# A change to a kernel

A Trainium2 kernel in raw Bass. Each change is traced through the code before it is run; then its result is given, and at the end why.

## The inputs

From the reference program:

~~~python
kernel_name = 'mk_audio_tower_d1_tok_audfeat256_r4_a5d4a3'
~~~

The reference program's inputs, by name, type and shape:

~~~text
x: float32 [64, 750, 64]
L0_tok_A_log: float32 [3, 64, 64]
L0_tok_D: float32 [3, 64]
L0_tok_W_dbc: float32 [3, 129, 64]
L0_tok_W_dt: float32 [3, 64, 1]
L0_tok_b_dt: float32 [3, 64]
L0_attn_W1: float32 [128, 64]
L0_attn_b1: float32 [128]
L0_attn_W_ih: float32 [192, 128]
L0_attn_b_ih: float32 [192]
L0_attn_W_hh: float32 [192, 64]
L0_attn_b_hh: float32 [192]
L0_ffn_router_w: float32 [8, 64]
L0_ffn_w1: float32 [8, 64, 64]
L0_ffn_b1: float32 [8, 64]
L0_ffn_w2: float32 [8, 64, 64]
L0_ffn_b2: float32 [8, 64]
~~~

## The kernel

This version passes the check below. Parts that the changes do not touch are left out, as marked.

~~~python
import concourse.bass as bass
from concourse import mybir
from contextlib import ExitStack
FP32 = mybir.dt.float32
BF16 = mybir.dt.bfloat16
ALU = mybir.AluOpType
ACT = mybir.ActivationFunctionType
HALF = 64
PAIRS = 32
T = 5
COLS = T * PAIRS
SEQ = [750, 375, 187]
CHUNKS = [-(-s // T) for s in SEQ]
FIRST = [0, CHUNKS[0], CHUNKS[0] + CHUNKS[1]]
TOTAL = sum(CHUNKS)
# ... lines 16 to 26 stand in the diff
    ctx = ExitStack()
    with ctx:
        def sb(name, shape, dt=FP32):
            return ctx.enter_context(nc.sbuf_tensor(name, shape, dt))
        def ps(name, shape):
# ... lines 32 to 56 stand in the diff
        sel = sb("sel", [128, 128], BF16)
# ... lines 58 to 72 stand in the diff
            for l in range(3):
                a, b = FIRST[l] + 2, FIRST[l] + CHUNKS[l] - 4
                if l == 2:
                    b -= 1
                n = (b - a + 1) // 3
                out.append(("loop", a, n))
                nxt = FIRST[l + 1] + 2 if l < 2 else TOTAL + 2
                out += [("one", p) for p in range(a + 3 * n, nxt)]
            return out
# ... lines 82 to 90 left out
                    _, a, n = item
                    with eng.Fori(0, n) as i:
                        turn[0] = i
                        for j in range(3):
                            period(i * 3 + (a + j), (a + j) % 3, layers(a + j), a + j)
        def wait(eng, s, value, least):
            if least > 0:
                eng.wait_ge(s, value)
        def snap(eng, v):
# ... lines 100 to 123 stand in the diff
                wait(sp, S["s_dd"], used, c0 - 2)
                sp.dma_start(xin[k][:], xT[bass.ds(at_c, 1), :, :].rearrange("c p n -> (c p) n")).then_inc(s_xt[k], 16)
            def load_y(c, c0, l):
                n, n0 = c - FIRST[l], c0 - FIRST[l]
                chunks = min(2, CHUNKS[l - 1] - 2 * n0)
                at_row, at_x = snap(sp, n * (2 * COLS)), snap(sp, n * 2)
                stored = snap(sp, (n * 2 + (FIRST[l - 1] + chunks)) * 80)
                x_stored = snap(sp, (n * 2 + chunks) * 16)
                used = snap(sp, c - FIRST[1])
                wait(sp, S["s_xs"], used, c0 - FIRST[1])
                sp.wait_ge(s_y[0], stored)
                sp.wait_ge(s_y[1], stored)
                if l == 2:
                    sp.wait_ge(S["s_x1s"], x_stored)
                rows = y_dram[l - 1].rearrange("t p f -> (t p) f")
                sp.dma_start(yld[:, 0:chunks * YT // 2, :],
                             rows[bass.ds(at_row, chunks * COLS), :].rearrange("(i r) f -> r i f", r=YROWS)).then_inc(S["s_yl"], 16)
                sp.dma_start(xprev[:, 0:chunks, :],
                             x_dram[l - 1][bass.ds(at_x, chunks), :, :].rearrange("c p n -> p c n")).then_inc(S["s_xp"], 16)
            def store_x(c, c0, l):
                at_c, there = snap(sp, c - FIRST[l]), snap(sp, c - (FIRST[1] - 1))
                sp.wait_ge(S["s_xin"], there)
                sp.dma_start(x_dram[l][bass.ds(at_c, 1), :, :].rearrange("c p n -> (c p) n"), xin[c0 % 3][:]).then_inc(S["s_x1s"], 16)
# ... lines 147 to 164 stand in the diff
                l = ls[3]
                if ls[4] == 0:
                    load_x(p + 3, p0 + 3, (p0 + 3) % 3)
                if ls[4]:
                    load_y(p + 3, p0 + 3, ls[4])
                if l is not None and l > 0:
                    store_x(c, c0, l)
                if l is not None:
# ... lines 173 to 199 stand in the diff
                        wait(pool, S["s_h"], p * SLOTS + (s - 1), p0 * SLOTS + s - 1)
                        nc.gpsimd.tensor_tensor(now, now, before, ALU.mult).then_inc(S["s_u"], 1)
# ... lines 202 to 215 stand in the diff
                for s in range(SLOTS):
                    t, es = s // 2, slice(32 * (s % 2), 32 * (s % 2) + 32)
                    if ls[1] is not None:
                        n = p * SLOTS + (s + 1)
                        dve.wait_ge(S["s_dxb"], n)
                        if s == 0:
# ... lines 222 to 237 stand in the diff
                        pairs = xprev[:].rearrange("p v (t n) -> p (v t) n", t=T)
                        nc.vector.tensor_tensor(xin[k][:].rearrange("p (t n) -> p t n", t=T), pairs[:, 0:2 * T:2, :], pairs[:, 1:2 * T:2, :],
# ... lines 240 to 342 stand in the diff
                            if s < SLOTS - 1 and ls[1] is not None:
                                dx_broadcast(p, p0, k, s + 1)
# ... lines 345 to 401 stand in the diff
GC = SEQ[2] // GS
GN = GS * PAIRS
NTOK = SEQ[2] * PAIRS
GROUP = 512
NG = -(-NTOK // GROUP)
TOK = NG * GROUP
TILES = GROUP // 128
PIECE_AT = (0, 2, 4, 6, 8, 9)
PIECES = len(PIECE_AT)
SEQS = 2 * PAIRS
E8 = 8
EPS = 1e-5
def tail(nc, io):
    ctx = ExitStack()
    with ctx:
        def sb(name, shape, dt=FP32):
            return ctx.enter_context(nc.sbuf_tensor(name, shape, dt))
        def ps(name, shape):
            return ctx.enter_context(nc.psum_tensor(name, shape, FP32))
        def sem(name):
            return ctx.enter_context(nc.semaphore(name))
        hT = sb("hT", [128, TOK])
        xT = sb("xnT", [128, TOK])
# ... lines 425 to 436 left out
        zt = sb("gzt", [HALF, SEQS])
# ... lines 438 to 446 left out
        ident = sb("tident", [128, 128])
        ones = sb("ones64", [128, 128])
        dsk = sb("tdsk", [128, 3])
# ... lines 450 to 458 left out
        NT = NG * TILES * 2
# ... lines 460 to 465 left out
        r3 = sb("r3v", [128, NT])
        he = [sb(f"he{k}", [128, 4, GROUP]) for k in range(2)]
        pd = [sb(f"pd{k}", [128, E8, HALF]) for k in range(2)]
        rd = [sb(f"rd{k}", [128, HALF]) for k in range(2)]
        ob = [sb(f"ob{k}", [128, TILES, 128]) for k in range(2)]
        bank = [ps(f"bank{k}", [128, 512]) for k in range(8)]
        names = ("t_c t_z t_w t_y0 t_y1 t_tr t_h t_mean t_xc t_sq t_var t_sd t_rs t_xn t_h1 t_gel t_gxm t_gx t_pg t_pn t_rz t_gz t_rh t_rn t_nt t_hc t_b3 t_br "
                 "t_nb t_hs t_h4 t2_mean t2_xc t2_sq t2_var t2_sd t2_rs t2_xn t_rt t_cp t_lg t_q t_ex t_e1 t_eg t_ps t_pm t_rd t_ob t_o0 t_o1").split()
# ... lines 474 to 480 stand in the diff
                body(1, 1, 1)
                start = 2
            with eng.Fori(start // 2, n // 2) as j:
                for u in range(2):
                    body(j * 2 + u, u, start + u)
            if n % 2:
                body(n - 1, 0, n - 1)
        def skewed(eng, n, first, second):
            first(0, 0, 0)
            def both(i, k, i0):
# ... lines 491 to 494 left out
        def wait(eng, s, value, least):
            if least > 0:
                eng.wait_ge(S[s], value)
        def cols(i, n=GROUP, off=0):
            return bass.ds(i * n + off, n)
        @block.sync
        def _(sp):
            n = 0
            def load(dst, src):
                nonlocal n
                n += 1
                sp.dma_start(dst, src).then_inc(S["t_c"], 16)
            for b in range(2):
# ... lines 508 to 514 stand in the diff
            load(b1[:], io["b1"])
            load(wih[:], io["WihT"])
            load(ident[:], io["ident"])
            load(ones[:], io["ones64"])
            load(eb1[:], io["eb1"])
# ... lines 520 to 526 stand in the diff
                load(ew2[h, :, h], io["ew2"][b])
                load(w1t[h, b, :], io["W1T"])
                load(rw[h, b, :], io["rwT"])
                load(ew1[h, b, :, :], io["ew1"])
            assert n == NLOAD, n
            sp.wait_ge(S["t_b3"], 5)
            sp.dma_start(eb2r[:], eb2p[:]).then_inc(S["t_br"], 16)
            def load_y(i, k, i0, rows=GROUP):
                at, used = (i * GROUP, i - 1) if isinstance(i, int) else (sp.snap(i * GROUP), sp.snap(i - 1))
                wait(sp, "t_tr", used, i0 - 1)
                full = rows // 128
                sp.dma_start(yl[k][:, 0:full, :], yrows[bass.ds(at, full * 128), :].rearrange("(k r) f -> r k f", r=128)).then_inc(S[f"t_y{k}"], 16)
# ... lines 539 to 545 left out
            def out(i, k, i0):
                at = i * GROUP if isinstance(i, int) else sp.snap(i * GROUP)
                done = (i + 1) * (2 * TILES) if isinstance(i, int) else sp.snap((i + 1) * (2 * TILES))
                sp.wait_ge(S["t_ob"], done)
                sp.dma_start(io["out"][bass.ds(at, GROUP), :].rearrange("(k r) f -> r k f", r=128), ob[k][:]).then_inc(S[f"t_o{k}"], 16)
# ... lines 551 to 555 left out
        def _(pool):
# ... lines 557 to 560 left out
            nc.gpsimd.memset(hT[:, CHUNKS[2] * COLS:TOK], 0.0).then_inc(S["t_z"], 1)
            nc.gpsimd.memset(eps[:], EPS).then_inc(S["t_z"], 1)
            def add_state(i, k, i0):
                pool.wait_ge(S["t_hc"], i * 2 + 2)
                nc.gpsimd.tensor_tensor(hT[:, cols(i, GN)], hx[:].rearrange("p s n -> p (s n)"), hT[:, cols(i, GN)], ALU.add).then_inc(S["t_h4"], 1)
            run2(pool, GC, add_state)
            def copy(i, k, i0):
                pool.wait_ge(S["t2_xn"], i + 1)
                wait(pool, "t_ps", (i - 1) * 8, i0 - 1)
                nc.gpsimd.tensor_tensor(hcp[k][:], hT[:, cols(i)], xT[:, cols(i)], ALU.add).then_inc(S["t_cp"], 1)
            run2(pool, NG, copy)
        @block.vector
        def _(dve):
            dve.wait_ge(S["t_c"], NC_)
            dve.wait_ge(S["t_z"], 6)
            nc.vector.tensor_scalar(whh[:, 0:128], whh[:, 0:128], 0.5, None, ALU.mult).then_inc(S["t_w"], 1)
            nc.vector.tensor_scalar(whh[:, 128:192], whh[:, 128:192], 0.25, None, ALU.mult).then_inc(S["t_w"], 1)
            nc.vector.tensor_tensor(brz[:, 0:1], brz[:, 0:1], brz[:, 1:2], ALU.add).then_inc(S["t_w"], 1)
            nc.vector.tensor_scalar(bn[:, 1:2], bn[:, 1:2], 0.5, None, ALU.mult).then_inc(S["t_w"], 1)
            for v in range(3):
                nc.vector.tensor_copy(eb2p[:, v, :], eb2[:]).then_inc(S["t_b3"], 1)
                if v < 2:
                    dve.wait_ge(S["t_b3"], 2 * v + 1)
                    nc.vector.tensor_tensor(eb2[:], eb2[:], eb2p[:, v, :], ALU.subtract).then_inc(S["t_b3"], 1)
                    dve.wait_ge(S["t_b3"], 2 * v + 2)
            dve.wait_ge(S["t_w"], 4)
            nc.vector.tensor_copy(cn[:], bn[:, 1:2].broadcast_to([HALF, SEQS])).then_inc(S["t_w"], 1)
            nc.vector.memset(hs[1][:, GS - 1, :], 0.0).then_inc(S["t_w"], 1)
            def skip(i, k, i0):
                dve.wait_ge(S["t_tr"], i + 1)
                nc.vector.scalar_tensor_tensor(hT[:, cols(i)], hT[:, cols(i)], dsk[:, 2:3], bank[k][:],
                                               ALU.mult, ALU.add).then_inc(S["t_h"], 1)
            def center(pre):
                def body(i, k, i0):
                    dve.wait_ge(S[pre + "_mean"], i + 1)
                    nc.vector.tensor_tensor(xT[:, cols(i)], hT[:, cols(i)], bank[2 + k][:], ALU.subtract).then_inc(S[pre + "_xc"], 1)
                return body
            def scale(pre):
                def body(i, k, i0):
# ... lines 600 to 602 left out
                    nc.vector.tensor_tensor(xT[:, cols(i)], xT[:, cols(i)], sd[k][:], ALU.mult).then_inc(S[pre + "_xn"], 1)
# ... lines 604 to 615 left out
            def gru(i, k, i0):
                for s in range(GS):
                    m = i * GS + s
                    n_ps = bank[6 + (s + k) % 2][0:HALF, 0:SEQS]
                    before = hs[k][:, s - 1, :] if s else hs[1 - k][:, GS - 1, :]
                    dve.wait_ge(S["t_rz"], m + 1)
                    dve.wait_ge(S["t_pn"], m + 1)
                    nc.vector.scalar_tensor_tensor(nt[:], rt[:], 1.0, n_ps, ALU.add, ALU.mult).then_inc(S["t_rh"], 1)
                    dve.wait_ge(S["t_rh"], m + 1)
                    nc.vector.tensor_tensor(nt[:], nt[:], gn[k][:, s, :], ALU.add).then_inc(S["t_rn"], 1)
                    wait(dve, "t_hs", m, i0 * GS + s)
                    dve.wait_ge(S["t_gz"], m + 1)
                    nc.vector.scalar_tensor_tensor(za[:], zt[:], 1.0, before, ALU.add, ALU.mult).then_inc(S["t_q"], 1)
                    dve.wait_ge(S["t_nt"], m + 1)
                    nc.vector.scalar_tensor_tensor(nb[:], zt[:], 1.0, nt[:], ALU.subtract, ALU.mult).then_inc(S["t_nb"], 1)
                    dve.wait_ge(S["t_nb"], m + 1)
                    dve.wait_ge(S["t_q"], m + 1)
                    if s == 0:
                        wait(dve, "t_hc", (i - 1) * 2, (i0 - 1) * 2)
                    nc.vector.scalar_tensor_tensor(hs[k][:, s, :], za[:], 0.5, nb[:], ALU.mult, ALU.subtract).then_inc(S["t_hs"], 1)
# ... lines 636 to 652 left out
            nc.vector.tensor_tensor(pr[:], lg[:], bc(r1), ALU.subtract).then_inc(S["t_lg"], 1)
# ... lines 654 to 693 left out
        def _(act):
# ... lines 695 to 708 left out
            def norm(pre):
                square(pre)(0, 0, 0)
                def both(i, k, i0):
# ... lines 712 to 718 left out
            def gates(i, k, i0, piece):
# ... lines 720 to 723 left out
                else:
# ... lines 725 to 727 left out
                    rows, out, bias = (128, grz[k], brz) if piece < 4 else (HALF, gn[k], bn)
# ... lines 729 to 757 left out
            def experts(i, k, i0):
                for b in range(2):
                    for m in range(4):
# ... lines 761 to 764 left out
                        nc.scalar.activation(he[b][:, m, :], bank[m % 2][:], ACT.Gelu, bias=eb1[:, m:m + 1]).then_inc(S["t_eg"], 1)
            run2(act, NG, experts)
        @block.tensor
        def _(pe):
            pe.wait_ge(S["t_c"], NC_)
            pe.wait_ge(S["t_z"], 6)
            def transpose_y(i, k, i0):
                pe.wait_ge(S[f"t_y{k}"], (i - k) * 8 + (32 if i0 == NG - 1 else 16))
                wait(pe, "t_h", i - 1, i0 - 1)
                for t in range(TILES):
                    last = nc.tensor.transpose(bank[k][:, t * 128:(t + 1) * 128], yl[k][:, t, :], ident[:])
                last.then_inc(S["t_tr"], 1)
            def mean(pre, i, k, i0):
                if pre == "t":
                    pe.wait_ge(S["t_h"], i + 1)
                wait(pe, pre + "_xc", i - 1, i0 - 1)
                nc.tensor.matmul(bank[2 + k][:], ones[:], hT[:, cols(i)], start=True, stop=True).then_inc(S[pre + "_mean"], 1)
            def var(pre, i, k, i0):
                pe.wait_ge(S[pre + "_sq"], i + 1)
                wait(pe, pre + "_sd", i - 1, i0 - 1)
# ... lines 785 to 796 left out
            def both(i, k, i0):
# ... lines 798 to 806 left out
            def inputs(i, k, i0, piece):
                if piece < 2:
                    wait(pe, "t_gel", i * 2, i0 * 2)
                    nc.tensor.matmul(bank[piece][:, 0:GN], w1t[:, piece, :], xT[:, cols(i, GN)], start=True, stop=True).then_inc(S["t_h1"], 1)
                else:
                    if piece == 2:
                        pe.wait_ge(S["t_gel"], i * 2 + 2)
                    before = (-1, 0, 1, 2)[piece - 2]
                    wait(pe, "t_gx", i * 4 + before, i0 * 4 + before)
                    g, b = slice(0, 128) if piece < 4 else slice(128, 192), piece % 2
                    last = nc.tensor.matmul(bank[4 + b][0:128 if piece < 4 else HALF, 0:GN], wih[:, g], hg[b][:], start=True, stop=True)
                    last.then_inc(S["t_gxm"], 1)
            for piece in range(PIECES):
                inputs(0, 0, 0, piece)
            def gru(i, k, i0, more=True):
                for s in range(GS):
# ... lines 823 to 825 left out
                    before = hs[k][:, s - 1, :] if s else hs[1 - k][:, GS - 1, :]
                    if s == 0:
                        pe.wait_ge(S["t_gx"], i * 4 + 4)
                    wait(pe, "t_gz", m - 1, m0 - 1)
                    wait(pe, "t_rh", m - 1, m0 - 1)
                    nc.tensor.matmul(g_ps, ident[:], grz[k][:, s, :], start=True, stop=False)
                    nc.tensor.matmul(n_ps, ident[0:HALF, 0:HALF], cn[:], start=True, stop=False)
                    wait(pe, "t_hs", m, m0)
                    nc.tensor.matmul(g_ps, whh[:, 0:128], before, start=False, stop=True).then_inc(S["t_pg"], 1)
                    nc.tensor.matmul(n_ps, whh[:, 128:192], before, start=False, stop=True).then_inc(S["t_pn"], 1)
# ... lines 836 to 843 left out
            for n in range(NT // 2):
                last = nc.tensor.matmul(bank[4 + n // (NT // 4)][:, n % (NT // 4) * 2 * E8:(n % (NT // 4) + 1) * 2 * E8], xT[:, n * 128:(n + 1) * 128],
                                        rw[:].rearrange("p b e -> p (b e)"), start=True, stop=True)
            last.then_inc(S["t_rt"], 1)
            def up(i, b, m, i0):
                n, n0 = i * 8 + (b * 4 + m), i0 * 8 + b * 4 + m
                wait(pe, "t_eg", n - 1, n0 - 1)
                nc.tensor.matmul(bank[m % 2][:], ew1[:, b, m, :], xT[:, cols(i)], start=True, stop=True).then_inc(S["t_e1"], 1)
            def down_one(i, k, b, j, i0):
# ... lines 853 to 857 left out
                wait(pe, "t_ob", n - 1, n0 - 1)
# ... lines 859 to 862 left out
                for m in range(4):
                    last = nc.tensor.matmul(bank[4 + v][:, m * 128:(m + 1) * 128], he[b][:, m, j * 128:(j + 1) * 128], ew2[:, m, :], start=False, stop=(m == 3))
                last.then_inc(S["t_ps"], 1)
# ... lines 866 to 879 left out
def program(nc, io):
    io["y2"] = nc.dram_tensor("y2", [CHUNKS[2] * T, PAIRS, 128], FP32, kind="Internal").ap()
    io["x2"] = nc.dram_tensor("x2", [CHUNKS[2], 128, COLS], FP32, kind="Internal").ap()
    ssm(nc, io)
    tail(nc, io)
def kernel(**inputs):
    import numpy as np
    import ml_dtypes
    import concourse.bacc as bacc
    from concourse.bass_utils import run_bass_kernel_spmd
    inp = {k: np.asarray(v) for k, v in inputs.items()}
    c0 = CHUNKS[0]
# ... lines 892 to 912 stand in the diff
        "WihT": lay(inp["L0_attn_W_ih"].T),
        "bih": lay(inp["L0_attn_b_ih"].reshape(3, HALF, 1)),
        "WhhT": lay(inp["L0_attn_W_hh"].T),
        "bhh": lay(inp["L0_attn_b_hh"].reshape(3, HALF, 1)),
        "ones64": mean,
        "ew1": lay(inp["L0_ffn_w1"].transpose(1, 0, 2).reshape(HALF, 4, 128)),
        "eb1": lay(inp["L0_ffn_b1"].reshape(4, 128).T),
        "ew2": lay(inp["L0_ffn_w2"].reshape(4, 2, HALF, HALF).transpose(1, 2, 0, 3)),
# ... lines 921 to 923 left out
        "down": np.tile(np.arange(8, 0, -1, dtype=f), (128, 1)),
    }
    nc = bacc.Bacc("TRN2", target_bir_lowering=False, num_devices=1)
    io = {k: nc.dram_tensor(k + "_in", a.shape, mybir.dt.from_np(a.dtype), kind="ExternalInput").ap() for k, a in arrays.items()}
    io["out"] = nc.dram_tensor("out", (TOK, 128), FP32, kind="ExternalOutput").ap()
# ... lines 929 to 932 left out
~~~

## The check

Each version is built for the chip and then run in the instruction-level simulator with its race detector on. The run must end, and the outputs must be finite and agree with the reference within bounds. A version can fail by a data race, a semaphore race, a deadlock, NaN or inf, wrong values, a read of memory that it has not written, or a refusal by the build. The simulator fills memory that was never written with NaN and refuses most reads of bytes that still belong to an earlier tile.

## Change 1, to the kernel above

~~~diff
--- before.py
+++ after.py
@@ -16,11 +16,16 @@
 SLOTS = 2 * T
 YROWS = 80
 YT = 2 * COLS // YROWS
-STEPS = HALF // 2
-SPARE = slice(2 * COLS, 3 * COLS)
-Z_STEP, B_STEP, C_STEP, P0_STEP, P1_STEP, TR_STEP = 2, 3, 1, 13, 17, 30
-DX_STEPS = (0, 4, 7, 10, 13, 17, 20, 23, 26, 29)
-Y_STEPS = (5, 12, 19, 26)
+GROUPS = [(q, (0, 3, 6, 9, 12, 14)[m], (3, 3, 3, 3, 2, 2)[m]) for m in range(6) for q in range(4)]
+STEPS = len(GROUPS)
+LIMB9 = range(9)
+YG = 4
+C_STEP, Z_STEP, YQ_STEP, TR_STEP = 0, 2, 19, 23
+CZ_STEP, ZA_STEP, ZL_STEP, P0_STEP, P1_STEP = 1, 3, 4, 10, 14
+DX_STEPS = (0, 2, 4, 7, 9, 11, 14, 16, 18, 21)
+Y_STEPS = (1, 3, 6, 8, 12, 14, 17, 19)
+EV_STEPS = (5, 10, 16, 21)
+DL_SLOT, R1_SLOT, P2_SLOT = 2, 4, 5
 def layer_of(g):
     return 2 if g >= FIRST[2] else 1 if g >= FIRST[1] else 0
 def ssm(nc, io):
@@ -32,25 +37,26 @@
             return ctx.enter_context(nc.psum_tensor(name, shape, FP32))
         def sem(name):
             return ctx.enter_context(nc.semaphore(name))
-        xT, AlogT, Dp, WT, Wr, Wdt, bdt, sel_d, id_d = (io[k] for k in ("xT", "AlogT", "D", "WT", "Wr", "Wdt", "bdt", "sel", "ident"))
+        xT, Alog, Dp, Wbd, Wdt, bdt, sel_d, id_d = (io[k] for k in ("xT", "Alog", "D", "Wbd", "Wdt", "bdt", "sel", "ident"))
         y_dram = [nc.dram_tensor(f"y{i}", [CHUNKS[i] * T, PAIRS, 128], FP32, kind="Internal").ap() for i in range(2)]
         y_dram.append(io["y2"])
         x_dram = [xT, nc.dram_tensor("x1", [CHUNKS[1], 128, COLS], FP32, kind="Internal").ap(), io["x2"]]
-        hb = [sb(f"h{k}", [128, HALF, T, PAIRS]) for k in range(3)]
+        hb = [sb(f"h{k}", [128, T, PAIRS, HALF]) for k in range(3)]
         row = [sb(f"row{k}", [128, 16, 2, COLS], BF16) for k in range(3)]
-        cz = [sb(f"cz{k}", [128, PAIRS, 32]) for k in range(3)]
+        al = sb("al", [128, 3, 16, 128], BF16)
+        cz = [sb(f"cz{k}", [128, PAIRS // 2, 2, 48]) for k in range(3)]
         xin = [sb(f"xin{k}", [128, COLS]) for k in range(3)]
         bt = [sb(f"bt{k}", [128, COLS]) for k in range(3)]
         zt = sb("zt", [128, COLS])
         rz = sb("rz", [128, COLS])
-        dd = sb("dd", [128, 2, COLS])
-        d3 = sb("d3", [128, 3, 2, COLS], BF16)
-        ysb = sb("ysb", [128, 8, T * HALF])
+        d3 = sb("d3", [128, 3, 2 * COLS], BF16)
+        ysb = sb("ysb", [128, YG, T * HALF])
         yld = sb("yld", [YROWS, YT, 128])
+        yq = sb("yq", [YROWS, YT, 4, 2, 16])
         xprev = sb("xprev", [128, 2, COLS])
-        wbd = sb("wbd", [128, 3, 3, 128])
-        wr = sb("wr", [128, 3])
-        at = sb("at", [128, 3, HALF])
+        wbd = sb("wbd", [128, 9, 128])
+        at = sb("at", [HALF, 3 * HALF])
+        as3 = sb("as3", [HALF, 3, 3, HALF], BF16)
         dsk = sb("dsk", [128, 3])
         wdt = sb("wdt", [128, 3])
         bd = sb("bd", [128, 3])
@@ -58,15 +64,20 @@
         ident = sb("ident", [128, 128])
         psX = ps("psX", [128, 2, 32, PAIRS])
         psD = [ps(f"psD{k}", [128, 512]) for k in range(2)]
-        psC = [ps(f"psC{k}", [128, 512]) for k in range(2)]
+        psC = ps("psC", [128, 512])
+        psS = ps("psS", [128, 512])
+        zone, bone, cone = slice(0, COLS), slice(COLS, 2 * COLS), slice(2 * COLS, 3 * COLS)
+        both = slice(0, 2 * COLS)
         S = {n: sem(n) for n in (
-            "s_const s_wz s_wd s_wrep s_ea s_at s_xt0 s_xt1 s_xt2 s_yl s_xp s_tr s_xo s_xs s_xin s_x1s s_rb s_za s_rz s_zl s_bt s_dl s_dd s_p0 "
-            "s_r1 s_bb s_p1 s_p2 s_row0 s_row1 s_row2 s_cp s_cz s_db s_exp s_dxb s_m s_u s_h s_c s_ev s_y0 s_y1 s_psz").split()}
+            "s_const s_w0 s_ea s_at s_as s_al s_xt0 s_xt1 s_xt2 s_yl s_yq s_xp s_tr s_xo s_xs s_xin s_x1s s_zb s_za s_rz s_zl s_bt s_dl s_dd s_p0 "
+            "s_r1 s_p1 s_p2 s_row0 s_row1 s_row2 s_cp s_cz s_db s_exp s_dxb s_m s_u s_h s_c s_ev s_y0 s_y1").split()}
         s_row = [S["s_row0"], S["s_row1"], S["s_row2"]]
         s_xt = [S["s_xt0"], S["s_xt1"], S["s_xt2"]]
         s_y = [S["s_y0"], S["s_y1"]]
         block = ctx.enter_context(nc.Block())
-        N_CONST = 10
+        NCONST = 7 * 16
+        ZEROED = 7
+        ROWS = 9 * 16
         turn = [0]
         def plan():
             out = [("one", p) for p in (-3, -2, -1, 0, 1)]
@@ -100,24 +111,19 @@
             return v if isinstance(v, int) else eng.snap(v)
         def thirds(c, c0):
             return turn[0] + (c0 // 3 + 1)
-        def y_step(i):
-            return Y_STEPS[i // 8]
         @block.sync
         def _(sp):
-            for b in range(2):
-                h = slice(b * 64, b * 64 + 64)
-                sp.dma_start(at[h, :, :], AlogT.rearrange("l n e -> n l e")).then_inc(S["s_const"], 16)
-                sp.dma_start(wr[h, :], Wr).then_inc(S["s_const"], 16)
-                sp.dma_start(dsk[h, :], Dp).then_inc(S["s_const"], 16)
-                sp.dma_start(wdt[h, :], Wdt).then_inc(S["s_const"], 16)
-                sp.dma_start(bd[h, :], bdt).then_inc(S["s_const"], 16)
+            sp.dma_start(at[:], Alog.rearrange("e l n -> e (l n)")).then_inc(S["s_const"], 16)
+            sp.dma_start(wbd[:], Wbd).then_inc(S["s_const"], 16)
+            sp.dma_start(dsk[:], Dp).then_inc(S["s_const"], 16)
+            sp.dma_start(wdt[:], Wdt).then_inc(S["s_const"], 16)
+            sp.dma_start(bd[:], bdt).then_inc(S["s_const"], 16)
             sp.dma_start(sel[:], sel_d).then_inc(S["s_const"], 16)
             sp.dma_start(ident[:], id_d).then_inc(S["s_const"], 16)
-            sp.wait_ge(S["s_wz"], 1)
-            for b in range(2):
-                h = slice(b * 64, b * 64 + 64)
-                for l in range(3):
-                    sp.dma_start(wbd[h, l, 1:3, h], WT[l, :, 1:129].rearrange("k (v n) -> k v n", v=2)).then_inc(S["s_wd"], 16)
+            def limbs_of_A(l):
+                for c in LIMB9:
+                    for b in range(2):
+                        sp.dma_start(al[16 * b + c:128:32, l, :, 64 * b:64 * b + 64], as3[:, l, c % 3, :]).then_inc(S["s_al"], 16)
             def load_x(c, c0, k):
                 at_c, used = snap(sp, c), snap(sp, c - 2)
                 wait(sp, S["s_cp"], used, c0 - 2)
@@ -147,18 +153,23 @@
             def rows_out(c, c0):
                 k = c0 % 3
                 sp.wait_ge(S["s_p2"], c + 1)
-                for b in range(2):
-                    for s in range(3):
-                        sp.dma_start(row[k][3 * b + s:128:32, :, :, :],
-                                     d3[b * 64:b * 64 + 64, s, :, :]).then_inc(s_row[k], 16)
+                for r in LIMB9:
+                    if r % 3 == 0:
+                        sp.dma_start(row[k][r:128:16, :, :, :], d3[:, r // 3, :]).then_inc(s_row[k], 16)
+                    else:
+                        sp.dma_start(row[k][r:128:16, :, 0, :], d3[:, r // 3, zone]).then_inc(s_row[k], 16)
             def store_y(c, c0, half, l):
-                at_t, there = [snap(sp, (c - FIRST[l]) * T + t) for t in range(T)], snap(sp, c * 8 + (4 * half + 4))
+                at_t, there = [snap(sp, (c - FIRST[l]) * T + t) for t in range(T)], snap(sp, c * YG + (2 * half + 2))
                 sp.wait_ge(S["s_ev"], there)
                 for t in range(T):
                     dst = y_dram[l][bass.ds(at_t[t], 1), 16 * half:16 * half + 16, :]
-                    sp.dma_start(dst.rearrange("t (g j) (b e) -> (j t b) g e", j=4, b=2),
-                                 ysb[t:128:16, 4 * half:4 * half + 4, t * HALF:(t + 1) * HALF]).then_inc(s_y[half], 16)
+                    sp.dma_start(dst.rearrange("t (g j h) (b e) -> (t j h b) g e", j=4, h=2, b=2),
+                                 ysb[t:128:8, 2 * half:2 * half + 2, t * HALF:(t + 1) * HALF]).then_inc(s_y[half], 16)
             def period(p, k, ls, p0):
+                if p0 == -3:
+                    sp.wait_ge(S["s_w0"], ZEROED)
+                    sp.wait_ge(S["s_as"], 5)
+                    limbs_of_A(0)
                 if 2 <= p0:
                     store_y(p - 2, p0 - 2, 1, layer_of(p0 - 2))
                 c, c0 = p + 2, p0 + 2
@@ -173,27 +184,33 @@
                     rows_out(c, c0)
                 if ls[0] is not None:
                     store_y(p - 1, p0 - 1, 0, ls[0])
+                if p0 == 0:
+                    limbs_of_A(1)
+                    limbs_of_A(2)
             run(sp, period)
             for h in range(2):
                 sp.wait_ge(s_y[h], 80 * TOTAL)
             sp.wait_ge(S["s_x1s"], 16 * (CHUNKS[1] + CHUNKS[2]))
         @block.gpsimd
         def _(pool):
-            nc.gpsimd.memset(wbd[:], 0.0).then_inc(S["s_wz"], 1)
+            nc.gpsimd.memset(al[:], 0.0).then_inc(S["s_w0"], 1)
             for k in range(3):
-                nc.gpsimd.memset(cz[k][:], 0.0).then_inc(S["s_psz"], 1)
+                nc.gpsimd.memset(row[k][:], 0.0).then_inc(S["s_w0"], 1)
+            for k in range(3):
+                nc.gpsimd.memset(cz[k][:], 0.0).then_inc(S["s_w0"], 1)
             def period(p, k, ls, p0):
                 l = ls[1]
                 if l is None:
                     return
                 for s in range(SLOTS):
                     t, es = s // 2, slice(32 * (s % 2), 32 * (s % 2) + 32)
-                    now = hb[k][:, es, t, :]
+                    now = hb[k][:, t, :, es]
                     if t == 0:
-                        pool.wait_ge(S["s_exp"], p * 64 + 32 * (s + 1))
-                        before = hb[(k + 2) % 3][:, es, T - 1, :]
+                        before = hb[(k + 2) % 3][:, T - 1, :, es]
                     else:
-                        before = hb[k][:, es, t - 1, :]
+                        before = hb[k][:, t - 1, :, es]
+                    if s == 0:
+                        pool.wait_ge(S["s_exp"], p * STEPS + STEPS)
                     if t == 0 and p0 in FIRST:
                         nc.gpsimd.memset(now, 0.0).then_inc(S["s_u"], 1)
                     else:
@@ -202,14 +219,19 @@
             run(pool, period)
         @block.vector
         def _(dve):
-            dve.wait_ge(S["s_const"], 16 * 12)
-            dve.wait_ge(S["s_wz"], 1)
-            for b in range(2):
-                h = slice(b * 64, b * 64 + 64)
-                for l in range(3):
-                    nc.vector.tensor_copy(wbd[h, l, 0, h], wr[h, l:l + 1].broadcast_to([64, 64])).then_inc(S["s_wrep"], 1)
             dve.wait_ge(S["s_ea"], 1)
             nc.vector.tensor_scalar(at[:], at[:], -1.0, None, ALU.mult).then_inc(S["s_at"], 1)
+            dve.wait_ge(S["s_at"], 1)
+            atv = at[:].rearrange("e (l n) -> e l n", l=3)
+            nc.vector.tensor_copy(as3[:, :, 0, :], atv).then_inc(S["s_as"], 1)
+            dve.wait_ge(S["s_as"], 1)
+            nc.vector.tensor_tensor(atv, atv, as3[:, :, 0, :], ALU.subtract).then_inc(S["s_as"], 1)
+            dve.wait_ge(S["s_as"], 2)
+            nc.vector.tensor_copy(as3[:, :, 1, :], atv).then_inc(S["s_as"], 1)
+            dve.wait_ge(S["s_as"], 3)
+            nc.vector.tensor_tensor(atv, atv, as3[:, :, 1, :], ALU.subtract).then_inc(S["s_as"], 1)
+            dve.wait_ge(S["s_as"], 4)
+            nc.vector.tensor_copy(as3[:, :, 2, :], atv).then_inc(S["s_as"], 1)
             def period(p, k, ls, p0):
                 c, c0, l2 = p + 2, p0 + 2, ls[3]
                 kx = c0 % 3
@@ -222,16 +244,16 @@
                             dve.wait_ge(S["s_bt"], p + 1)
                         b_t = bt[k][:, t * PAIRS:(t + 1) * PAIRS].unsqueeze(1).broadcast_to([128, 32, PAIRS])
                         nc.vector.tensor_tensor(psX[:, s % 2], psX[:, s % 2], b_t, ALU.mult).then_inc(S["s_m"], 1)
-                        now = hb[k][:, es, t, :]
+                        now = hb[k][:, t, :, es]
                         dve.wait_ge(S["s_m"], n)
                         dve.wait_ge(S["s_u"], n)
-                        nc.vector.tensor_tensor(now, now, psX[:, s % 2], ALU.add).then_inc(S["s_h"], 1)
-                    if s == 9 and ls[4]:
+                        nc.vector.tensor_tensor(now, now, psX[:, s % 2].rearrange("p e n -> p n e"), ALU.add).then_inc(S["s_h"], 1)
+                    if s == SLOTS - 1 and ls[4]:
                         l4, n4, c4 = ls[4], p + (3 - FIRST[1]), p0 + 3 - FIRST[1]
                         dve.wait_ge(S["s_tr"], n4 + 1)
                         dve.wait_ge(S["s_xp"], (n4 + 1) * 16)
                         nc.vector.scalar_tensor_tensor(xprev[:].rearrange("p v n -> p (v n)"), xprev[:].rearrange("p v n -> p (v n)"), dsk[:, l4 - 1:l4],
-                                                       psC[0][:, 0:2 * COLS], ALU.mult, ALU.add).then_inc(S["s_xo"], 1)
+                                                       psS[:, both], ALU.mult, ALU.add).then_inc(S["s_xo"], 1)
                         dve.wait_ge(S["s_xo"], n4 + 1)
                         dve.wait_ge(S["s_cp"], p + 1)
                         wait(dve, S["s_x1s"], (n4 - 2) * 16, (c4 - 2) * 16)
@@ -240,103 +262,104 @@
                                                 ALU.add).then_inc(S["s_xs"], 1)
                     if l2 is None:
                         continue
-                    if s == 3:
+                    if s == DL_SLOT:
                         dve.wait_ge(S["s_zl"], c + 1)
                         dve.wait_ge(S["s_rz"], c + 1)
-                        wait(dve, S["s_p2"], c, c0)
-                        nc.vector.tensor_tensor(dd[:, 0, :], zt[:], rz[:], ALU.add).then_inc(S["s_dl"], 1)
+                        nc.vector.tensor_tensor(psS[:, zone], psS[:, zone], rz[:], ALU.add).then_inc(S["s_dl"], 1)
                         dve.wait_ge(S["s_dl"], c + 1)
-                        nc.vector.tensor_tensor(dd[:, 1, :], dd[:, 0, :], xin[kx][:], ALU.mult).then_inc(S["s_dd"], 1)
-                    if s == 4:
+                        dve.wait_ge(S["s_bt"], c + 1)
+                        nc.vector.tensor_tensor(psS[:, bone], psS[:, zone], xin[kx][:], ALU.mult).then_inc(S["s_dd"], 1)
+                    if s == R1_SLOT:
                         dve.wait_ge(S["s_p0"], c + 1)
-                        nc.vector.tensor_tensor(dd[:], dd[:], d3[:, 0], ALU.subtract).then_inc(S["s_r1"], 1)
-                    if s == 5:
+                        nc.vector.tensor_tensor(psS[:, both], psS[:, both], d3[:, 0], ALU.subtract).then_inc(S["s_r1"], 1)
+                    if s == P2_SLOT:
                         dve.wait_ge(S["s_p1"], c + 1)
-                        nc.vector.tensor_tensor(d3[:, 2], dd[:], d3[:, 1], ALU.subtract).then_inc(S["s_p2"], 1)
+                        nc.vector.tensor_tensor(d3[:, 2], psS[:, both], d3[:, 1], ALU.subtract).then_inc(S["s_p2"], 1)
             run(dve, period)
         @block.scalar
         def _(act):
             act.preload_act_table_set("natural_log_exp_and_others")
-            act.wait_ge(S["s_const"], 16 * 12)
+            act.wait_ge(S["s_const"], NCONST)
             nc.scalar.activation(at[:], at[:], ACT.Exp).then_inc(S["s_ea"], 1)
-            act.wait_ge(S["s_at"], 1)
             def period(p, k, ls, p0):
                 c, c0, l2 = p + 2, p0 + 2, ls[3]
                 kx = c0 % 3
                 ke = (k + 1) % 3
-                for i in range(STEPS):
+                for i, (q, j, ne) in enumerate(GROUPS):
                     if i == 0 and l2:
                         act.wait_ge(S["s_xs"], c - (FIRST[1] - 1))
                         nc.scalar.activation(xin[kx][:], xin[kx][:], ACT.Copy, scale=0.5).then_inc(S["s_xin"], 1)
                     if i == 0 and ls[2] is not None:
-                        wait(act, S["s_c"], (p - 1) * 8, (p0 - 1) * 8)
+                        wait(act, S["s_c"], (p - 1) * YG, (p0 - 1) * YG)
                         wait(act, S["s_u"], (p - 1) * SLOTS + 2, (p0 - 1) * SLOTS + 2)
-                    if i == Z_STEP and l2 is not None:
+                    if i == CZ_STEP and ls[1] is not None:
+                        act.wait_ge(S["s_cp"], p + 1)
+                        if p0 < 3:
+                            act.wait_ge(S["s_w0"], ZEROED)
+                        for b in range(2):
+                            h = slice(b * 64, b * 64 + 64)
+                            nc.scalar.activation(cz[k][h, :, :, 8 * b:8 * b + T], psS[h, cone].rearrange("p (t m h) -> p m h t", t=T, h=2),
+                                                 ACT.Copy).then_inc(S["s_cz"], 1)
+                    if i == ZA_STEP and l2 is not None:
+                        act.wait_ge(S["s_zb"], c + 1)
                         wait(act, S["s_dl"], c, c0)
-                        act.wait_ge(S["s_rb"], c + 1)
-                        z = psD[i % 2][:, SPARE]
+                        z = psS[:, zone]
                         nc.scalar.activation(zt[:], z, ACT.Abs, bias=bd[:, l2:l2 + 1], scale=wdt[:, l2:l2 + 1]).then_inc(S["s_za"], 1)
                         nc.scalar.activation(rz[:], z, ACT.Relu, bias=bd[:, l2:l2 + 1], scale=wdt[:, l2:l2 + 1]).then_inc(S["s_rz"], 1)
-                    if i == B_STEP and l2 is not None:
+                        wait(act, S["s_m"], (c - 2) * SLOTS, (c0 - 2) * SLOTS)
+                        nc.scalar.activation(bt[kx][:], psS[:, bone], ACT.Copy).then_inc(S["s_bt"], 1)
                         act.wait_ge(S["s_za"], c * 2 + 1)
                         nc.scalar.activation(zt[:], zt[:], ACT.Exp, scale=-1.0).then_inc(S["s_za"], 1)
-                        act.wait_ge(S["s_bb"], c + 1)
-                        wait(act, S["s_m"], (c - 2) * SLOTS, (c0 - 2) * SLOTS)
-                        nc.scalar.activation(bt[kx][:], psD[i % 2][:, SPARE], ACT.Copy).then_inc(S["s_bt"], 1)
-                    if i == B_STEP + 1 and l2 is not None:
+                    if i == ZL_STEP and l2 is not None:
                         act.wait_ge(S["s_za"], c * 2 + 2)
-                        nc.scalar.activation(zt[:], zt[:], ACT.Ln, bias=1.0).then_inc(S["s_zl"], 1)
-                    if i == C_STEP and ls[1] is not None:
-                        act.wait_ge(S["s_cp"], p + 1)
-                        for b in range(2):
-                            h = slice(b * 64, b * 64 + 64)
-                            nc.scalar.activation(cz[k][h, :, 16 * b:16 * b + T], psD[i % 2][h, SPARE].rearrange("p (t n) -> p n t", t=T),
-                                                 ACT.Copy).then_inc(S["s_cz"], 1)
+                        act.wait_ge(S["s_rz"], c + 1)
+                        nc.scalar.activation(psS[:, zone], zt[:], ACT.Ln, bias=1.0).then_inc(S["s_zl"], 1)
                     if i == P0_STEP and l2 is not None:
                         act.wait_ge(S["s_dd"], c + 1)
                         if c0 > 0:
-                            act.wait_ge(s_row[(c0 - 1) % 3], thirds(c - 1, c0 - 1) * 96)
-                        nc.scalar.activation(d3[:, 0], dd[:], ACT.Copy).then_inc(S["s_p0"], 1)
+                            act.wait_ge(s_row[(c0 - 1) % 3], thirds(c - 1, c0 - 1) * ROWS)
+                        nc.scalar.activation(d3[:, 0], psS[:, both], ACT.Copy).then_inc(S["s_p0"], 1)
                     if i == P1_STEP and l2 is not None:
                         act.wait_ge(S["s_r1"], c + 1)
-                        nc.scalar.activation(d3[:, 1], dd[:], ACT.Copy).then_inc(S["s_p1"], 1)
+                        nc.scalar.activation(d3[:, 1], psS[:, both], ACT.Copy).then_inc(S["s_p1"], 1)
+                    if i == YQ_STEP and ls[4]:
+                        n4 = p + (3 - FIRST[1])
+                        act.wait_ge(S["s_yl"], (n4 + 1) * 16)
+                        wait(act, S["s_tr"], n4, p0 + 3 - FIRST[1])
+                        for b in range(2):
+                            nc.scalar.activation(yq[:, :, :, b, :], yld[:, :, 64 * b:64 * b + 64].rearrange("r i (q e) -> r i q e", q=4),
+                                                 ACT.Copy).then_inc(S["s_yq"], 1)
+                    if ls[0] is not None and i in EV_STEPS:
+                        evac(p - 1, p0 - 1, EV_STEPS.index(i))
                     if ls[2] is not None:
                         act.wait_ge(S["s_db"], (p + 1) * STEPS + (i + 1))
-                        for e in (2 * i, 2 * i + 1):
-                            nc.scalar.activation(hb[ke][:, e], psD[i % 2][:, (e % 2) * COLS:(e % 2 + 1) * COLS].rearrange("p (t n) -> p t n", t=T),
-                                                 ACT.Exp, scale=at[:, ls[2], e:e + 1]).then_inc(S["s_exp"], 1)
-                    for g in range(8):
-                        if ls[0] is not None and i == y_step(4 * g + 3) + 1:
-                            evac(p - 1, p0 - 1, g)
+                        e0 = 16 * q + j
+                        nc.scalar.activation(hb[ke][:, :, :, e0:e0 + ne].rearrange("p t n e -> p e t n"),
+                                             psD[i % 2][:, 0:ne * COLS].rearrange("p (e t n) -> p e t n", e=ne, t=T),
+                                             ACT.Exp).then_inc(S["s_exp"], 1)
             def evac(c, c0, g):
-                act.wait_ge(S["s_c"], c * 8 + (g + 1))
-                if g % 4 == 0:
-                    wait(act, s_y[g // 4], c * 80, c0)
-                nc.scalar.activation(ysb[:, g, :], psC[g % 2][:, 0:T * HALF], ACT.Copy).then_inc(S["s_ev"], 1)
+                act.wait_ge(S["s_c"], c * YG + (g + 1))
+                if g % 2 == 0:
+                    wait(act, s_y[g // 2], c * 80, c0)
+                nc.scalar.activation(ysb[:, g, :], psC[:, 0:T * HALF], ACT.Copy).then_inc(S["s_ev"], 1)
             run(act, period)
         @block.tensor
         def _(pe):
-            pe.wait_ge(S["s_const"], 16 * 12)
-            pe.wait_ge(S["s_wd"], 16 * 6)
-            pe.wait_ge(S["s_wrep"], 6)
-            pe.wait_ge(S["s_psz"], 3)
+            pe.wait_ge(S["s_const"], NCONST)
+            pe.wait_ge(S["s_w0"], ZEROED)
             def dx_broadcast(c, c0, k, s):
                 t = s // 2
                 wait(pe, S["s_h"], c * SLOTS + (s - 1), c0 * SLOTS + s - 1)
-                for q in (0, 1):
-                    e4 = 2 * (s % 2) + q
-                    r = slice(32 * e4, 32 * e4 + 6)
-                    last = nc.tensor.matmul(psX[:, s % 2, 16 * q:16 * q + 16, :], sel[r, :], row[k][r, :, 1, t * PAIRS:(t + 1) * PAIRS],
+                for v in (0, 1):
+                    q = 2 * (s % 2) + v
+                    r = slice(32 * q, 32 * q + 32)
+                    last = nc.tensor.matmul(psX[:, s % 2, 16 * v:16 * v + 16, :], sel[r, :], row[k][r, :, 1, t * PAIRS:(t + 1) * PAIRS],
                                             start=True, stop=True)
                 last.then_inc(S["s_dxb"], 1)
             def period(p, k, ls, p0):
                 c, c0, l2 = p + 2, p0 + 2, ls[3]
                 kx = c0 % 3
                 ke = (k + 1) % 3
-                if p0 == -1:
-                    pe.wait_ge(S["s_rz"], 1)
-                    pe.wait_ge(S["s_za"], 1)
-                    pe.wait_ge(S["s_bt"], 1)
                 for i in range(STEPS):
                     for s in range(SLOTS):
                         if i == DX_STEPS[s]:
@@ -345,57 +368,58 @@
                             if s == SLOTS - 1 and ls[2] is not None:
                                 dx_broadcast(p + 1, p0 + 1, ke, 0)
                     if ls[2] is not None:
-                        if i == Z_STEP + 2 and l2 is not None:
-                            pe.wait_ge(S["s_rz"], c + 1)
-                            pe.wait_ge(S["s_za"], c * 2 + 1)
-                        if i == B_STEP + 2 and l2 is not None:
-                            pe.wait_ge(S["s_bt"], c + 1)
-                        if i == C_STEP + 2 and ls[1] is not None:
+                        delta_broadcast(p + 1, p0 + 1, ke, i, ls[2])
+                    if i == C_STEP and ls[1] is not None:
+                        wait(pe, S["s_p2"], min_chunk(p + 2, p0 + 2), p0 + 2)
+                        if ls[3]:
+                            pe.wait_ge(S["s_xo"], c - (FIRST[1] - 1))
+                        nc.tensor.matmul(psS[:, cone], wbd[:, 3 * ls[1] + 2, :], xin[k][:], start=True, stop=True).then_inc(S["s_cp"], 1)
+                    if i == Z_STEP and l2 is not None:
+                        if ls[1] is not None:
                             pe.wait_ge(S["s_cz"], p * 2 + 2)
-                        delta_broadcast(p + 1, p0 + 1, ke, i)
-                    if i == Z_STEP and l2 is not None:
+                        wait(pe, S["s_p2"], c, c0)
                         if l2 == 0:
                             pe.wait_ge(s_xt[kx], thirds(c, c0) * 16)
                         else:
                             pe.wait_ge(S["s_xin"], c - (FIRST[1] - 1))
-                        nc.tensor.matmul(psD[i % 2][:, SPARE], wbd[:, l2, 0, :], xin[kx][:], start=True, stop=True).then_inc(S["s_rb"], 1)
-                    if i == B_STEP and l2 is not None:
-                        nc.tensor.matmul(psD[i % 2][:, SPARE], wbd[:, l2, 1, :], xin[kx][:], start=True, stop=True).then_inc(S["s_bb"], 1)
-                    if i == C_STEP and ls[1] is not None:
-                        if ls[2] is None:
-                            pe.wait_ge(S["s_exp"], (p + 1) * HALF)
-                        nc.tensor.matmul(psD[i % 2][:, SPARE], wbd[:, ls[1], 2, :], xin[k][:], start=True, stop=True).then_inc(S["s_cp"], 1)
+                        nc.tensor.matmul(psS[:, zone], wbd[:, 3 * l2, :], xin[kx][:], start=True, stop=True)
+                        nc.tensor.matmul(psS[:, bone], wbd[:, 3 * l2 + 1, :], xin[kx][:], start=True, stop=True).then_inc(S["s_zb"], 1)
                     if i == TR_STEP and ls[4]:
                         n4 = p + (3 - FIRST[1])
-                        pe.wait_ge(S["s_yl"], (n4 + 1) * 16)
-                        pe.wait_ge(S["s_ev"], (p - 1) * 8 + 7)
+                        pe.wait_ge(S["s_yq"], (n4 + 1) * 2)
+                        wait(pe, S["s_p2"], min_chunk(p + 3, p0 + 3), p0 + 3)
                         for j in range(YT):
-                            last = nc.tensor.transpose(psC[0][:, j * YROWS:(j + 1) * YROWS], yld[:, j, :], ident[0:YROWS, 0:YROWS])
+                            last = nc.tensor.transpose(psS[:, j * YROWS:(j + 1) * YROWS], yq[:, j].rearrange("r q b e -> r (q b e)"),
+                                                       ident[0:YROWS, 0:YROWS])
                         last.then_inc(S["s_tr"], 1)
-                    if ls[0] is not None:
-                        for j in range(PAIRS):
-                            if y_step(j) == i:
-                                y_matmul(p - 1, p0 - 1, (k + 2) % 3, j)
-            def delta_broadcast(c, c0, k, ep):
-                if ep == 0:
-                    pe.wait_ge(s_row[k], thirds(c, c0) * 96)
-                if c0 > 0 or ep >= 2:
-                    pe.wait_ge(S["s_exp"], c * 64 + 2 * (ep - 1))
-                r = slice(32 * (ep // 8), 32 * (ep // 8) + 6)
-                nc.tensor.matmul(psD[ep % 2][:, 0:2 * COLS], sel[r, :], row[k][r, 2 * (ep % 8):2 * (ep % 8) + 2, 0, :],
-                                 start=True, stop=True).then_inc(S["s_db"], 1)
-            def y_matmul(c, c0, k, i):
-                g, j = i // 4, i % 4
+                    if ls[0] is not None and i in Y_STEPS:
+                        y_matmul(p - 1, p0 - 1, (k + 2) % 3, Y_STEPS.index(i))
+            def min_chunk(v, v0):
+                return v if v0 <= TOTAL else TOTAL
+            def delta_broadcast(c, c0, k, i, l):
+                q, j, ne = GROUPS[i]
                 if i == 0:
+                    pe.wait_ge(s_row[k], thirds(c, c0) * ROWS)
+                    if c0 in FIRST:
+                        pe.wait_ge(S["s_al"], 18 * 16 * (3 if l else 1))
+                if c0 > 0 or i >= 2:
+                    pe.wait_ge(S["s_exp"], c * STEPS + (i - 1))
+                r = slice(32 * q, 32 * q + 32)
+                for v in range(ne):
+                    last = nc.tensor.matmul(psD[i % 2][:, v * COLS:(v + 1) * COLS], al[r, l, j + v, :], row[k][r, j + v, 0, :], start=True, stop=True)
+                last.then_inc(S["s_db"], 1)
+            def y_matmul(c, c0, k, n):
+                g, h = n // 2, n % 2
+                if n == 0:
                     pe.wait_ge(S["s_h"], (c + 1) * SLOTS)
                     pe.wait_ge(S["s_cz"], (c + 1) * 2)
-                if i == 0 and FIRST[1] - 3 <= c0 < TOTAL - 3:
-                    pe.wait_ge(S["s_xo"], c + (4 - FIRST[1]))
-                if j == 0 and (c0 > 0 or g >= 2):
-                    pe.wait_ge(S["s_ev"], c * 8 + (g - 1))
-                last = nc.tensor.matmul(psC[g % 2][32 * j:32 * j + 32, 0:T * HALF], cz[k][:, i, :], hb[k][:, :, :, i].rearrange("p e t -> p t e"),
-                                        start=True, stop=True)
-                if j == 3:
+                if h == 0:
+                    wait(pe, S["s_ev"], c * YG + g, c0 * YG + g)
+                czv = cz[k][:].rearrange("p m h x -> p m (h x)")
+                for j in range(4):
+                    last = nc.tensor.matmul(psC[32 * j:32 * j + 32, 0:T * HALF], czv[:, 4 * g + j, 32 * h:32 * h + 32], hb[k][:, :, 8 * g + 2 * j + h, :],
+                                            start=(h == 0), stop=(h == 1))
+                if h == 1:
                     last.then_inc(S["s_c"], 1)
             run(pe, period)
 GS = 11
@@ -474,7 +498,7 @@
         S = {n: sem(n) for n in names}
         yrows = io["y2"].rearrange("t p f -> (t p) f")
         block = ctx.enter_context(nc.Block())
-        NLOAD = 26
+        NLOAD = 33
         def run2(eng, n, body, start=0):
             if start == 0:
                 body(0, 0, 0)
@@ -508,7 +532,7 @@
                 h = slice(64 * b, 64 * b + 64)
                 load(brz[h, 0:1], io["bih"][b])
                 load(brz[h, 1:2], io["bhh"][b])
-                load(dsk[h, :], io["D"])
+                load(dsk[h, :], io["Dt"])
             load(bn[:, 0:1], io["bih"][2])
             load(bn[:, 1:2], io["bhh"][2])
             load(whh[:], io["WhhT"])
@@ -520,7 +544,10 @@
             load(eb2[:], io["eb2"])
             load(one3[:], io["one3"])
             load(down[:], io["down"])
-            load(hT[:, 0:CHUNKS[2] * COLS].rearrange("p (c n) -> p c n", n=COLS), io["x2"].rearrange("c p n -> p c n"))
+            for b in range(2):
+                for q in range(4):
+                    load(hT[64 * b + 16 * q:64 * b + 16 * q + 16, 0:CHUNKS[2] * COLS].rearrange("p (c n) -> p c n", n=COLS),
+                         io["x2"][:, 32 * q + 16 * b:32 * q + 16 * b + 16, :].rearrange("c p n -> p c n"))
             sp.wait_ge(S["t_z"], 6)
             for b in range(2):
                 h = slice(64 * b, 64 * b + 64)
@@ -892,21 +919,28 @@
     f = np.float32
     def lay(a):
         return np.ascontiguousarray(a)
-    sel = np.zeros((128, 128), ml_dtypes.bfloat16)
-    for q in range(4):
-        for b in range(2):
-            sel[32 * q + 3 * b:32 * q + 3 * b + 3, 64 * b:64 * b + 64] = 1
+    def by_quarter(a):
+        return lay(np.broadcast_to(a.reshape(4, 1, 16, -1), (4, 2, 16, a.size // HALF)).reshape(128, -1))
+    sel = np.zeros((4, 2, 16, 2, HALF), ml_dtypes.bfloat16)
+    for b in range(2):
+        sel[:, b, (0, 3, 6), b] = 1
+    wdbc = inp["L0_tok_W_dbc"]
+    wbd = np.zeros((4, 2, 16, 3, 3, 128), f)
+    for b in range(2):
+        wbd[:, b, :, :, 0].reshape(4, 16, 3, 4, 2, 16)[:, :, :, :, b, :] = wdbc[:, 0, :].T.reshape(4, 16, 3, 1, 1)
+        for v in range(2):
+            wbd[:, b, :, :, 1 + v, HALF * b:HALF * b + HALF] = wdbc[:, 1 + 64 * v:65 + 64 * v, :].transpose(2, 0, 1).reshape(4, 16, 3, HALF)
     mean = np.zeros((128, 128), f)
     mean[0:64, 0:64] = mean[64:128, 64:128] = 1.0 / HALF
     arrays = {
-        "xT": lay(inp["x"].reshape(2, PAIRS, c0, T, HALF).transpose(2, 0, 4, 3, 1).reshape(c0, 128, COLS)),
-        "AlogT": lay(inp["L0_tok_A_log"].transpose(0, 2, 1)),
-        "D": lay(inp["L0_tok_D"].T),
-        "Wr": lay(inp["L0_tok_W_dbc"][:, 0, :].T),
-        "WT": lay(inp["L0_tok_W_dbc"].transpose(0, 2, 1)),
-        "Wdt": lay(inp["L0_tok_W_dt"][:, :, 0].T),
-        "bdt": lay(inp["L0_tok_b_dt"].T),
-        "sel": sel,
+        "xT": lay(inp["x"].reshape(2, PAIRS, c0, T, 4, 16).transpose(2, 4, 0, 5, 3, 1).reshape(c0, 128, COLS)),
+        "Alog": lay(inp["L0_tok_A_log"].transpose(1, 0, 2)),
+        "D": by_quarter(lay(inp["L0_tok_D"].T)),
+        "Dt": lay(inp["L0_tok_D"].T),
+        "Wbd": wbd.reshape(128, 9, 128),
+        "Wdt": by_quarter(lay(inp["L0_tok_W_dt"][:, :, 0].T)),
+        "bdt": by_quarter(lay(inp["L0_tok_b_dt"].T)),
+        "sel": sel.reshape(128, 128),
         "ident": np.eye(128, dtype=f),
         "W1T": lay(inp["L0_attn_W1"].T),
         "b1": lay(inp["L0_attn_b1"][:, None]),
~~~

### Trace

1. The diff, in order.
 - Constants: STEPS 32 → 24 groups (q, j, ne), with new step tables.
 - Buffers: hb is now [128,T,PAIRS,64]; al, as3 and yq are new; cz is wider; dd, wr and psC[1] go; psS is new.
 - Semaphores: s_w0, s_as, s_al, s_yq and s_zb are added.
 - SP: constants, limbs_of_A, nine row DMAs per chunk, stride-8 y stores.
 - Pool: seven memsets, one s_exp wait.
 - DVE: limb split of A; delta work in psS.
 - ACT: C/z/B evacuation, yq copy, 24 Exp.
 - PE: delta by 32-row limb products, paired y matmuls.
 - Tail: NLOAD 33, eight hT loads. Host: new layouts.

2. Space. Per partition in bytes: hb 122880, row 30720, al 12288, cz 18432, xin and bt 3840, zt and rz 1280, d3 1920, ysb 5120, yld and yq 4096, xprev 1280, wbd 4608, at 768, as3 1152, sel 256, ident 512, small ones 36. The total is 209188, against about 208 KiB usable on trn2 by the Trainium skill's SBUF page. It fits by about 3,600 bytes. PSUM: psX 4 banks, psD 2, psC 1, psS 1, which makes 8.

3. Setup counts. Seven constant DMAs give 112 = NCONST. Memsets are 1+3+3 = 7 = ZEROED. DVE no longer waits on s_const, but `dve.wait_ge(S["s_ea"], 1)` follows ACT's NCONST wait, so dsk is ordered. as3: increments 1 to 5 are each waited before the dependent op, and SP waits for 5.

4. Can `s_al >= 288` be met by the limbs of layers 1 and 2? PE tests it in period -1. SP issues those limbs after `rows_out(2)` in period 0, which needs s_p2 = 3. DVE gives that in slot 5 of period 0, after s_dxb of chunk 0, which PE posts after its wait. The question closes. FIRST[1]=150 and FIRST[2]=225 are reached at p=149 and p=224, both outside the loops (2..145, 152..220, 227..256), and there 864 = 18*16*3.

5. Layout of the limb product. al partition 32q+16b+c holds A limb c%3; row partition 32q+16b+r holds delta limb r//3. `row[k][r:128:16, ...]` takes 8 partitions × 16, matching d3's (q,b,e16). All nine products are summed. Rows 9..15, and the dx slot of rows with r%3 != 0, stay zero from the memsets; sel picks rows 0, 3 and 6. Three outputs of 160 columns make 480 ≤ 512. Every matmul of one group is on one row tile q, and the two dx matmuls on different row tiles go to different psX banks, so no two row tiles share a bank unordered: psD[i%2] is reused only after s_exp `c*STEPS + (i-1)`, that is, group i-2 read.

6. y matmul. The slices of the 96-wide pair are 0..31 and 32..63; the second pair's data lies at 48+8b, relative 16+8b. Output partition is 32j+16h+8b+t, from pair 8g+2j+h. `start=(h == 0)` clears each quadrant separately, so all four j stay open safely until h=1. `ysb[t:128:8, ...]` lists (j,h,b), as the destination does. The stored order is natural (b e), which the tail expects.

7. psS has three engines on one bank. Chain for period p:
 - C matmul waits s_p2 ≥ p+2 and, for later layers, s_xo ≥ c-149, exactly the previous period's count n4+1 = p-147.
 - ACT reads cone after s_cp; z and B wait s_cz p*2+2.
 - ACT reads z and B after s_zb and writes Ln into zone after s_rz; DVE adds after s_zl, and overwrites bone after s_bt.
 - P0, R1, P1 and P2 alternate by s_dd, s_p0, s_r1, s_p1.
 - The transpose waits s_p2 ≥ p+3.
 DVE's zone add does not wait s_bt, but s_zl comes from Ln, later on the strict-FIFO ScalarE queue, with `act.wait_ge(S["s_za"], c * 2 + 2)` between. The accesses are ordered.

8. Last periods: at p=261 and 262 l2 is None, so no z matmul waits on s_cz. Could C of chunk 262 overwrite cone while ACT still reads chunk 261's? PE's period 261 delta groups wait on s_exp increments that ACT posts after its cz copies in FIFO order, and y_matmul waits on s_ev from step 5. Closed by those waits. min_chunk caps s_p2 at 263.

9. Operand rules. `psS[:, zone] + rz`, `psS[:, zone] * xin`, and psS minus d3 each have one PSUM tensor input, and their PSUM outputs are fp32. Pool touches SBUF only. Free dimensions number at most three.

10. Deadlock by hand, middle trip. DVE slot 2 needs s_zl at ACT step 4, fed by PE step 2; PE step 9 needs slot 3, later than that. ACT step 10 (P0) needs DVE slot 2, whose dx comes at PE step 2. ACT step 14 (P1) needs R1 at slot 4, dx from PE step 7. PE step 16 needs slot 6, after P2, which needs ACT step 14, fed by PE up to 13. Evacuations at 5, 10, 16, 21 follow y pairs 1/3, 6/8, 12/14, 17/19. PE step 23 waits s_yq from ACT step 19; DVE slot 9 waits that transpose, while PE step 21 needs only slot 8. No cycle.

11. Reuse. hb[ke] is rewritten after s_c (p-1)*4 and s_u. bt waits s_m (c-2)*10, chunk p-1's products. row[k] is rewritten after s_p2 c+1, by when DVE has consumed chunk p-1's dx. d3 waits 144 per use. yld is reloaded after s_xs, behind s_tr and s_yq; yq itself waits s_tr n4. Pool waits 24 exps at s=0, so every later slice is written.

12. Host and tail. wbd's `reshape(4, 16, 3, 4, 2, 16)` splits only the contiguous last axis, so it is a view and the assignment takes. x is (q,b,e); D, Wdt and bdt go through by_quarter alike. yq reorders y to (q b e) before the transpose, matching xprev. The tail reads x2 rows 32q+16b into hT rows 64b+16q, with Dt natural. Loads: 26-1+8 = 33.

13. Weighing: no fault was followed to a failure. The riskiest access is the shared psS bank, where the C matmul lands after DVE's and ACT's work; `wait(pe, S["s_p2"], min_chunk(p + 2, p0 + 2), p0 + 2)` together with the s_xo wait closes it. The forecast is that the version passes, with the residual risk in bank ordering that leans on ScalarE's FIFO.

Verdict before the run: it passes the check (chance of passing: 77 in 100).

### Result

The version passed the check. It also gave the right result on a Trainium2 chip.

## Why change 1 passed

A near version failed with a semaphore race:

~~~text
SemaphoreRace: PE (I-9679) waits for semaphore $105 s_al >= 576, which can be met by SP (I-115) (incremented it to 304), SP (I-116) (incremented it to 320), SP (I-117) (incremented it to 336), SP (I-118) (incremented it to 352), SP (I-119) (incremented it to 368), SP (I-120) (incremented it to 384), SP (I-121) (incremented it to 400), SP (I-122) (incremented it to 416), SP (I-123) (incremented it to 432), SP (I-124) (incremented it to 448), SP (I-125) (incremented it to 464), SP (I-126) (incremented it to 480), SP (I-127) (incremented it to 496), SP (I-128) (incremented it to 512), SP (I-129) (incremented it to 528), SP (I-130) (incremented it to 544), SP (I-131) (incremented it to 560), SP  [cut]
~~~

From that version to this one:

~~~diff
--- before.py
+++ after.py
@@ -402,5 +402,5 @@
                     pe.wait_ge(s_row[k], thirds(c, c0) * ROWS)
                     if c0 in FIRST:
-                        pe.wait_ge(S["s_al"], 18 * 16 * (l + 1))
+                        pe.wait_ge(S["s_al"], 18 * 16 * (3 if l else 1))
                 if c0 > 0 or i >= 2:
                     pe.wait_ge(S["s_exp"], c * STEPS + (i - 1))
~~~

The near version broke at `s_al`, one semaphore fed by all 54 limb DMAs, 18 per layer. `limbs_of_A(1)` and `limbs_of_A(2)` are issued back to back at the end of the `p0 == 0` period, with no wait between.

The near version waited `18 * 16 * (l + 1)`, which is 576 for layer 1. Its message names SP I-115 as the increment to 304, that is 288 + 16, the first of those 36 DMAs (likely layer 1's first limb). Since both batches are in flight together, increments from layer 2 can stand in for layer 1's, so 576 does not prove that layer 1's limbs landed.

The Trainium skill's DMA page states the rule: a queue does not order one DMA's writes after an earlier DMA's writes, and a shared count can pass early when two are in flight. The message shows the checker enforcing it.

`18 * 16 * (3 if l else 1)` asks for 864, the full total, which no subset can reach. Layer 0 may keep 288, because SP reaches the later limbs only after `rows_out` waits `s_p2` of 3. That needs chunk 0's `s_dxb`, which PE posts after its own 288 wait.

The version passed in the simulator and, separately, on a chip. The near version on a chip: not run.

The trace in hindsight. The forecast was right. Step 4 decided it: it closed the 288 wait through `rows_out(2)`, `s_p2` and `s_dxb`, and computed 864 for the later layers. It did not say why 576 would be unsafe, the mixing that the near run shows, and step 13 ranked `psS` as riskier.

The recount gives 209188 bytes with about 3,600 spare, loops 2..145, 152..220 and 227..256, and 33 loads.

The period steps rest partly on the left-out lines that define `ls` and `run`; step 12's load count does not show `NC_`, which is not printed. The passes settle the open doubt about `psS` bank ordering for these runs, in the simulator and on the chip each for itself.

To carry over. When several batches of DMAs increment one semaphore and two batches can be in flight together, check that each wait asks for the total of all that may be in flight, or that the next batch can be issued only after the wait is passed or after the increments that the wait counts have landed.
